# A change to a kernel

A Trainium2 kernel in raw Bass. Each change is traced through the code before it is run; then its result is given, and at the end why.

## The inputs

From the reference program:

~~~python
kernel_name = 'mk_seq_preln_d1_jaxref_r4_7b0c52'
~~~

The reference program's inputs, by name, type and shape:

~~~text
L0_attn_x: float32 [2, 2048, 256]
L0_attn_Wq: float32 [256, 256]
L0_attn_Wk: float32 [256, 256]
L0_attn_Wv: float32 [256, 256]
L0_attn_Wb: float32 [256, 4]
L0_attn_conv_q: float32 [256, 1, 4]
L0_attn_conv_k: float32 [256, 1, 4]
L0_attn_conv_v: float32 [256, 1, 4]
L0_attn_g: float32 [64]
L0_attn_Wo: float32 [256, 256]
L0_ffn_centroids: float32 [8, 256]
L0_ffn_routing_bias: float32 [8]
L0_ffn_Wfc_r: float32 [8, 1024, 256]
L0_ffn_Wproj_r: float32 [8, 256, 1024]
L0_ffn_Wfc_sh: float32 [2, 1024, 256]
L0_ffn_Wproj_sh: float32 [2, 256, 1024]
~~~

## The kernel

This version passes the check below. Parts that the changes do not touch are left out, as marked.

~~~python
from contextlib import ExitStack
import numpy as np
import concourse.bass as bass
from concourse import mybir
ALU = mybir.AluOpType
ACT = mybir.ActivationFunctionType
F32 = mybir.dt.float32
F16 = mybir.dt.float16
I32 = mybir.dt.int32
AX_X = mybir.AxisListType.X
P = 128
BATCH, SEQ, D = 2, 2048, 256
TOK = BATCH * SEQ
NH, HD = 4, 64
CH = 64
TAPS = 4
EPS = 1e-5
DB = D // P
GRP = 512
GT = GRP // P
GROUPS = TOK // GRP
ROUNDS = GROUPS // BATCH
GCH = GRP // CH
LEVELS = 6
FF = 1024
FB = FF // P
N_SH, N_RT, TOPK = 2, 8, 2
SLOTS = N_SH + N_RT
PIECE = 1024
PIECES = 2 * DB * FF // PIECE
CONSTS_MADE = 2 + 2 * BATCH
CONSTS_IN = 16 * 10
XT = 256
XB = XT // P
X_TILES = TOK // XT
S_TILES = X_TILES // 2
S_UNITS = N_SH * S_TILES
R_TILES = TOK * TOPK // XT + N_RT - 1
TTOK = TOK // P
IDX_COLS = R_TILES * XB
COMBINES = 2 * XB * TOPK
RANK_STEP = 2
LANE_TILES = 8
LANES_HOT = TOPK * TTOK // LANE_TILES
ROUTE_IN = 9
TABLE_STEP = 8
PEELED = S_TILES - 2
X_SCALE = 256.0
W_SCALE = 256.0
H_SCALE = 64.0
class Ring:
    def __init__(self, banks, fills, sem_full, sem_empty):
        self.banks, self.fills = banks, fills
        self.at = {name: i for i, (name, _) in enumerate(fills)}
        self.sem_full, self.sem_empty = sem_full, sem_empty
        self.count = {e: sum(o == e for _, o in fills) for e in sem_empty}
        self.rank = [sum(o == e for _, o in fills[:i]) for i, (_, e) in enumerate(fills)]
    def bank(self, name):
        return self.banks[self.at[name] % len(self.banks)]
    def full(self, n, name):
        return self.sem_full, n * len(self.fills) + self.at[name] + 1
    def empty(self, n, name):
        i = self.at[name]
        e = self.fills[i][1]
        return self.sem_empty[e], n * self.count[e] + self.rank[i] + 1
    def free(self, n, name):
        i = self.at[name]
        if i >= len(self.banks):
            return self.empty(n, self.fills[i - len(self.banks)][0])
        last = [k for k in range(len(self.fills)) if k % len(self.banks) == i % len(self.banks)][-1]
        e = self.fills[last][1]
        return self.sem_empty[e], n * self.count[e]
FRONT_FILLS = (
    [(f"proj{m}", "act") for m in range(3 * DB)]
    + [(f"tokK{h}", "dve") for h in range(2)]
    + [(f"{c}T{d}", "act") for c in ("K", "Kb") for d in range(DB)]
    + [("AT", "act")]
    + [(f"tokQ{h}", "dve") for h in range(2)]
    + [(f"QT{d}", "act") for d in range(DB)]
    + [(f"tokV{h}", "dve") for h in range(2)]
    + [("X", "dve")]
)
BACK_FILLS = (
    [(f"{w}{s}", "act" if w == "Y" else "dve")
     for s in range(1, LEVELS) for w in ("Y", "Z", "ZT") if (w, s) != ("Z", LEVELS - 1)]
    + [(f"{w}T{d}", "dve") for w in ("W", "U") for d in range(DB)]
)
TAIL_FILLS = (
    [(f"otok{h}", "dve") for h in range(2)]
    + [(f"oT{d}", "act") for d in range(DB)]
    + [(f"attn{h}", "dve") for h in range(2)]
    + [(f"x2nT{d}", "act") for d in range(DB)]
)
AHEAD_FILLS = [(f"xnT{d}", "act") for d in range(DB)] + [("beta", "act")]
SLOTS_A = 19
W_SLOT = 11
TABLE_ROOM = (N_RT * PIECES - 13) * PIECE
TABLE_PIECE = N_SH * PIECES + N_RT * PIECES - 13
class Tile:
    def __init__(self, phase, v, par, half):
        self.phase, self.v, self.par, self.half = phase, v, par, half
    @property
    def seq(self):
        return self.v + (0, S_TILES, S_TILES + R_TILES)[self.phase]
    @property
    def rows(self):
        return self.v + (S_TILES if self.phase == 2 else 0)
    def unit(self, e=0):
        if self.phase == 1:
            return self.v + S_UNITS, self.par
        base = 0 if self.phase == 0 else S_UNITS + R_TILES
        return N_SH * self.v + (base + e), (base + e) % 2
def shared_tile(phase, v, j, h):
    return Tile(phase, v, j if phase == 0 else (S_TILES + R_TILES + j) % 2, h)
def routed_on(b):
    return (R_TILES + 1 - b) // 2
def shared_order(eng, phase, turn, up, down, between=None):
    def step(v, j, h, last=False):
        t, after = shared_tile(phase, v, j, h), shared_tile(phase, v + 1, 1 - j, h + j)
        if not last:
            turn(after)
        up(t, 1)
        down(t, 0)
        if isinstance(v, int) and between:
            between(2 * v)
        if not last:
            up(after, 0)
        down(t, 1)
        if isinstance(v, int) and between:
            between(2 * v + 1)
    turn(shared_tile(phase, 0, 0, 0))
    up(shared_tile(phase, 0, 0, 0), 0)
    peeled = PEELED if phase == 0 else 0
    for v in range(peeled):
        step(v, v % 2, v // 2)
    if peeled < S_TILES - 2:
        with eng.Fori(peeled // 2, S_TILES // 2 - 1) as k:
            for j in range(2):
                step(2 * k + j, j, k)
    for v in range(S_TILES - 2, S_TILES):
        step(v, v % 2, v // 2, last=v == S_TILES - 1)
def routed_order(eng, turn, up, down):
    def step(i, j, h, left):
        if left >= 1:
            up(Tile(1, i + 1, 1 - j, h + j))
        if left >= 2:
            turn(Tile(1, i + 2, j, h + 1))
        down(Tile(1, i, j, h))
    turn(Tile(1, 0, 0, 0))
    up(Tile(1, 0, 0, 0))
    turn(Tile(1, 1, 1, 0))
    pairs = (R_TILES - 2) // 2
    with eng.Fori(0, pairs) as k:
        for j in range(2):
            step(2 * k + j, j, k, 2)
    for i in range(2 * pairs, R_TILES):
        step(i, i % 2, i // 2, R_TILES - 1 - i)
def has(n, k):
    return not isinstance(n, int) or n >= k
def build(nc, x, w_qkv, w_beta, conv_w, g_col, w_o, cent, bias, w_ffn,
          ident, lvl_masks, eye2, head_sel, block_tri, row_iota, tile_iota, pref, lane_iota, col_iota, tok_base, part_iota, out):
    ctx = ExitStack()
    with ctx:
        def sb(name, shape, dt=F32):
            return ctx.enter_context(nc.sbuf_tensor(name, shape, dt))
        def sem(name):
            return ctx.enter_context(nc.semaphore(name))
        base_d = nc.dram_tensor("base_d", (TOK, D), F32).ap()
        x2n_d = nc.dram_tensor("x2n_d", (TOK, D), F32).ap()
        acc_d = nc.dram_tensor("acc_d", (TOK, D), F32).ap()
        ys_d = nc.dram_tensor("ys_d", (R_TILES * XT, D), F32).ap()
        W = sb("W", [P, SLOTS * PIECES, 2, PIECE], F16)
        arena = W[:, N_SH * PIECES:, :, :].rearrange("p a b c -> p (a b c)").bitcast(F32)
        late_room = sb("late_room", [P, 8192])
        rooms = [[arena, 0, N_RT * PIECES * PIECE], [late_room[:], 0, 8192]]
        def early(*shape):
            n = int(np.prod(shape))
            room = next(r for r in rooms if r[1] + n <= r[2])
            a = room[0][:, room[1]:room[1] + n]
            room[1] += n
            if len(shape) == 1:
                return a
            names = "abcd"[:len(shape)]
            return a.rearrange(f"p ({' '.join(names)}) -> p {' '.join(names)}",
                               **{k: s for k, s in zip(names[1:], shape[1:])})
        idt = sb("idt", [P, P])
        wstage = sb("wstage", [P, 2, PIECE])
        logits = sb("logits", [P, TTOK, N_RT])
        def carve(room, start, shape, dt=F32):
            n = int(np.prod(shape)) // (2 if dt == F16 else 1)
            a = room[:, start:start + n]
            a = a.bitcast(dt) if dt != F32 else a
            if len(shape) > 1:
                names = "abcd"[:len(shape)]
                a = a.rearrange(f"p ({' '.join(names)}) -> p {' '.join(names)}",
                                **{k: z for k, z in zip(names[1:], shape[1:])})
            return a, start + n
        late = 0
        xg, bt, yo, xs, hs = [], [], [], [], []
        for tiles, shape, dt in ((xg, (XB, D), F32), (bt, (XB, D), F32), (yo, (XB, D), F32),
                                 (xs, (2, DB, XT), F16), (hs, (2, FB, XT), F16)):
            for _ in range(2):
                tile, late = carve(late_room[:], late, shape, dt)
                tiles.append(tile)
        assert late <= 8192
        at = TABLE_ROOM
        scr = {}
        for name, shape, dt in (("laneh", (TOPK * TTOK, P), F16), ("colh", (2, TOPK * TTOK, IDX_COLS), F16),
                                ("lanec", (P,), F32), ("colc", (IDX_COLS,), F32), ("tilec", (TTOK,), F32),
                                ("partc", (1,), F32), ("lanef", (TOPK, TTOK), F32), ("colf", (TOPK, TTOK), F32),
                                ("partrow", (IDX_COLS,), F32)):
            scr[name], at = carve(arena, at, shape, dt)
        for name, shape in (("rc", (2, P)), ("prefc", (N_RT,)), ("biasc", (N_RT,)), ("kc", (X_TILES,)),
                            ("tc", (R_TILES,)), ("onec", (TTOK,)), ("z", (TTOK, N_RT)), ("sc", (TTOK, N_RT)),
                            ("bl", (TTOK, N_RT)), ("oh1", (TTOK, N_RT)), ("oh2", (TTOK, N_RT)),
                            ("mask", (TTOK, N_RT)), ("tmp", (TTOK, N_RT)), ("inc", (TTOK, N_RT)),
                            ("pos", (TTOK, N_RT)), ("m", (TTOK,)), ("mx", (TTOK,)), ("s12", (2, TTOK)),
                            ("p12", (2, TTOK)), ("cmp", (N_RT, X_TILES)), ("nb", (N_RT,)), ("tb", (N_RT,)),
                            ("start", (N_RT,)), ("cmpt", (R_TILES, N_RT)), ("es", (R_TILES,))):
            scr[name], at = carve(arena, at, shape)
        assert at <= N_RT * PIECES * PIECE
        score_diff = sb("score_diff", [P, TTOK])
        eid = sb("eid", [P, R_TILES], I32)
        pos_i = sb("pos_i", [P, 2, TTOK], I32)
        lane = sb("lane", [P, 2, TTOK], I32)
        col = sb("col", [P, 2, TTOK], I32)
        wtop = sb("wtop", [P, 2, TTOK])
        idx = sb("idx", [P, IDX_COLS], I32)
        gath = sb("gath", [P, 2, XB], I32)
        at = 0
        acc, yrow = [], []
        for m in range(2 * XB):
            if m < XB:
                tile, at = carve(arena, at, (D,))
                acc.append(tile)
            tile, at = carve(arena, at, (TOPK, D))
            yrow.append(tile)
        lastidx = sb("lastidx", [P, 4, TOPK], I32)
        wqkv = early(DB, 3 * D)
        wo = early(DB, D)
        wb = early(DB, NH)
        cen = early(DB, N_RT)
        cw = early(3 * DB, TAPS)
        gcol = early(DB)
        masks = early(LEVELS, P)
        minus2i = early(P)
# ... lines 247 to 262 left out
        KT = early(DB, GRP)
        KbT = early(DB, GRP)
        QT = early(DB, GRP)
        AT = early(GT, P)
        CT = early(LEVELS - 1, GT, P)
        X = early(GT, P)
        XTr = early(GT, P)
        Y = early(GT, P)
        prod = early(2 * DB, GRP)
        Wc = early(2, DB, GCH, BATCH)
        PR = early(2, DB, GCH)
# ... lines 274 to 292 left out
        ps = ctx.enter_context(nc.psum_tensor("ps", [P, 8, 512], F32))
# ... lines 294 to 384 left out
        SH_PIECES = N_SH * PIECES
        assert SH_PIECES == GROUPS
        def tokens(ap, b, it):
            return ap[bass.ds(b * SEQ + it * GRP, GRP), :].rearrange("(k p) d -> p k d", p=P)
        passed = sem("passed")
        kept, pe_idle, act_idle = sem("kept"), sem("pe_idle"), sem("act_idle")
        def rows_of(ap, t):
            return ap[bass.ds(t * XT, XT), :].rearrange("(k p) d -> p k d", p=P)
        def piece(n, half):
            return W[:, n:n + 1, half, :] if isinstance(n, int) else W[:, bass.ds(n, 1), half, :]
        def weight(slot, k, half, cols):
            if isinstance(slot, int):
                return W[:, slot * PIECES + k, half, cols]
            return W[:, bass.ds(slot + k, 1), half, cols].rearrange("p a n -> p (a n)")
        def x_there(t):
            if t.phase == 1:
                return x_gathered[t.par], 16 * XB * (t.half + 1)
            return shared_in(x_loaded[t.par], t)
        def shared_in(s, t):
            return s, 16 * (t.half + (1 if t.phase == 0 else S_TILES // 2 + 1))
        def y_stores(t):
            return t.half + (0, S_TILES // 2, S_TILES // 2 + routed_on(t.par))[t.phase]
        def ups_before(t):
            return t.unit()[0] - (N_SH if t.phase == 0 else 1)
        def settled(eng, s, value):
            eng.wait_ge(s, value)
            eng.sem_inc(passed, 1)
# ... lines 412 to 414 left out
            def load_ahead(b, it):
                n = 2 * it + b
                if has(n, 1):
                    sp.wait_ge(xn_ready, GT * n)
                sp.dma_start(xl, tokens(x, b, it)).then_inc(xl_in[b], 16)
# ... lines 420 to 424 left out
            def load_piece(n):
                sp.dma_start(wstage[:, 0, :], w_ffn[bass.ds(n, 1)].rearrange("a p n -> p (a n)")).then_inc(w_in, 16)
# ... lines 427 to 457 left out
            def load_tile(t):
                if has(t.seq, 2):
                    sp.wait_ge(x_turned, t.seq - 1)
                sp.dma_start(xg[t.par], rows_of(x2n_d, t.rows)).then_inc(x_loaded[t.par], 16)
            def load_base(t):
                if t.phase == 2 and not has(t.v, 2):
                    sp.wait_ge(y_out, S_UNITS)
                elif has(t.v, 2):
                    sp.wait_ge(y_out, t.unit()[0] - 3)
                sp.dma_start(bt[t.par], rows_of(base_d, t.rows)).then_inc(base_in[t.par], 16)
            def load_pieces(u):
                for q in range(2):
                    if has(u, 1):
                        sp.wait_ge(rw_low, 2 * u + (q - 1))
                    src = w_ffn[bass.ds(2 * u + (SH_PIECES + q), 1)].rearrange("a p n -> p (a n)")
                    sp.dma_start(wstage[:, q, :], src).then_inc(rw_in[q], 16)
            sp.wait_ge(w_split, SH_PIECES)
            def first_half(v, j, h):
                t = shared_tile(0, v, j, h)
                if not isinstance(v, int) or v + 2 < S_TILES:
                    load_tile(shared_tile(0, v + 2, j, h + 1))
                if not isinstance(v, int) or v + 1 < S_TILES:
                    load_pieces(2 * v + 2)
                    load_pieces(2 * v + 3)
                if not isinstance(v, int) or v + 2 < S_TILES:
                    load_base(shared_tile(0, v + 2, j, h + 1))
                sp.wait_ge(y_out, 2 * v + 2)
                sp.dma_start(rows_of(acc_d, v), yo[t.par]).then_inc(y_stored[t.par], 16)
# ... lines 486 to 494 left out
            def store_routed(t):
                sp.wait_ge(y_out, t.unit()[0] + 1)
                dst = ys_d[bass.ds(t.v * XT, XT), :].rearrange("(k p) d -> p k d", p=P)
                sp.dma_start(dst, yo[t.par]).then_inc(y_stored[t.par], 16)
# ... lines 499 to 508 left out
            def load_acc(v, j):
                sp.dma_start(acc[j], acc_d[bass.ds((2 * v + j) * P, P), :]).then_inc(acc_in[j], 16)
# ... lines 511 to 571 left out
            def tail(slot, b, it):
                n = 2 * it + b
                if slot == 5:
                    pool.wait_ge(stats2, 3 * n + 3)
                    pool.tensor_tensor(rstd2, rstd2, minus_half[:, 0:GT], ALU.pow).then_inc(rstd2_ready, 1)
                if slot == 8:
                    pool.wait_ge(x2n_ready, GT * n + GT)
                    pool.tensor_tensor(xr, xr, x2n, ALU.add).then_inc(base_ready, 1)
            def ahead(slot, b, it):
                n = 2 * it + b
                if slot == 9:
                    pool.wait_ge(stats, 3 * n + 3)
                    pool.tensor_tensor(rstd, rstd, minus_half[:, 0:GT], ALU.pow).then_inc(rstd_ready, 1)
            run_attention(pool, front, back, tail, ahead)
            def gather(i, b, h):
                pool.wait_ge(x_turned, i + S_TILES - 1)
                if has(h, 1):
                    pool.wait_ge(x_gathered[b], 16 * XB * h)
                pool.tensor_copy(gath[:, b, :], idx[:, bass.ds(i * XB, XB)]).then_inc(gath_copied, 1)
                settled(pool, gath_copied, i + 1)
                for c in range(XB):
                    pool.indirect_dma_start(
                        out=xg[b][:, c], out_offset=None, in_=x2n_d,
                        in_offset=bass.IndirectOffsetOnAxis(ap=gath[:, b, c:c + 1], axis=0)).then_inc(x_gathered[b], 16)
# ... lines 596 to 605 left out
            def fetch(v, m):
                if has(v, 1):
                    pool.wait_ge(combined, COMBINES * v + (TOPK * (m + 1) - COMBINES))
                t = 2 * v + (m if m < XB else TTOK // 2 + m - XB)
                pool.tensor_copy(lastidx[:, m, :], pos_i[:, :, bass.ds(t, 1)].rearrange("p a b -> p (a b)")).then_inc(gath_copied, 1)
                settled(pool, gath_copied, 2 * XB * v + (R_TILES + m + 1))
                for c in range(TOPK):
                    pool.indirect_dma_start(
                        out=yrow[m][:, c], out_offset=None, in_=ys_d,
                        in_offset=bass.IndirectOffsetOnAxis(ap=lastidx[:, m, c:c + 1], axis=0)).then_inc(y_in[m], 16)
# ... lines 616 to 624 left out
            def put(ring, n, name, dst):
                act.wait_ge(*ring.full(n, name))
                act.copy(dst, ring.bank(name)).then_inc(ring.empty(n, name)[0], 1)
            def front(slot, b, it):
                n = 2 * it + b
                def silu(m):
                    act.wait_ge(conv_step, 3 * DB * (TAPS - 1) * n + (TAPS - 1) * (m + 1))
                    act.activation(qkvT[:, m], qkvT[:, m], ACT.Silu).then_inc(silu_done, 1)
                    if m < 2 * DB:
                        act.wait_ge(silu_done, 3 * DB * n + m + 1)
                        act.activation(sqT[:, m], qkvT[:, m], ACT.Square).then_inc(squares, 1)
                def project(m):
                    if m == 0:
                        act.wait_ge(hist_saved, n + 1)
                        if has(n, 1):
                            act.wait_ge(*fr.full(n - 1, "tokV1"))
                    act.wait_ge(*fr.full(n, f"proj{m}"))
                    act.copy(pre[:, m, TAPS - 1:], fr.bank(f"proj{m}")).then_inc(pre_ready, 1)
                    act.activation(qkvT[:, m], fr.bank(f"proj{m}"), ACT.Copy,
                                   scale=cw[:, m, TAPS - 1:TAPS]).then_inc(fr.empty(n, f"proj{m}")[0], 1)
# ... lines 645 to 665 left out
            def back(slot, b, it):
                n = 2 * it + b
                if slot < 10 and slot % 2 == 0:
                    put(bk, n, f"Y{slot // 2 + 1}", Y.rearrange("p k t -> p (k t)"))
                if slot == 14:
                    act.wait_ge(o_ready, n + 1)
                    for d in range(DB):
                        act.activation(osqT[:, d], oT[:, d], ACT.Square).then_inc(o_sq, 1)
# ... lines 674 to 710 left out
            def x_high_half(t):
                act.wait_ge(x_turned, t.seq + 1)
                if has(t.seq, 2):
                    act.wait_ge(up_done, 4 * ups_before(t))
                act.activation(xs[t.par][:, 0].rearrange("p d t -> p (d t)"), ps[:, 6, :], ACT.Copy,
                               scale=X_SCALE).then_inc(x_high, 1)
            def unit(n, b):
                def gelu(c):
                    act.wait_ge(up_done, 4 * n + c + 1)
                    act.activation(ps[:, c, :], ps[:, c, :], ACT.Gelu,
                                   scale=1.0 / (X_SCALE * W_SCALE)).then_inc(gelu_done, 1)
                def high(c):
                    act.wait_ge(gelu_done, 4 * n + c + 1)
                    act.activation(hs[b][:, 0, 2 * c:2 * c + 2].rearrange("p f t -> p (f t)"), ps[:, c, :],
                                   ACT.Copy, scale=H_SCALE).then_inc(h_high, 1)
# ... lines 726 to 732 left out
            def shared_unit(t, e):
                unit(*t.unit(e))
                if t.phase == 0:
                    n = t.unit(e)[0]
                    for q in range(2):
                        act.wait_ge(rw_in[q], 16 * (n + 1))
                        if 2 * n + SH_PIECES + q == TABLE_PIECE:
                            act.wait_ge(table_done, 1)
                        act.activation(piece(2 * n + (SH_PIECES + q), 0), wstage[:, q:q + 1, :], ACT.Copy,
                                       scale=W_SCALE).then_inc(rw_high, 1)
            def nothing(*_):
                pass
# ... lines 745 to 751 left out
        def _(pe):
            pe.wait_ge(consts_made, CONSTS_MADE)
            pe.wait_ge(const_in, CONSTS_IN)
            def fill(ring, n, name):
                if has(n, 1) or ring.at[name] >= len(ring.banks):
                    pe.wait_ge(*ring.free(n, name))
                return ring.bank(name)
            def by_tile(ring, n, name, product):
                to = fill(ring, n, name)
                for k in range(GT):
                    last = product(to[:, k * P:(k + 1) * P], k)
                last.then_inc(ring.sem_full, 1)
            def turn_back(ring, n, name, src, d):
                by_tile(ring, n, name, lambda to, k: pe.transpose(to, src[:, k, d * P:(d + 1) * P], idt[:]))
            def turn_out(ring, n, name, src, h):
                to = fill(ring, n, name)
                for k in range(2):
                    for d in range(DB):
                        last = pe.transpose(to[:, k * D + d * P:k * D + (d + 1) * P],
                                            src[:, d, (2 * h + k) * P:(2 * h + k + 1) * P], idt[:])
                last.then_inc(ring.sem_full, 1)
            def head_sums(dst, src):
                for k in range(GT):
                    for d in range(DB):
                        at = k * NH + d * (P // HD)
                        last = pe.matmul(dst[:, at:at + P // HD], src[:, d, k * P:(k + 1) * P], headsel,
                                         start=True, stop=True)
                return last
            def front(slot, b, it):
                n = 2 * it + b
                def project(m, d):
                    to = fill(fr, n, f"proj{m}") if d == 0 else fr.bank(f"proj{m}")
                    mm = pe.matmul(to, wqkv[:, d, m * P:(m + 1) * P], xnT[:, d], start=(d == 0), stop=(d == DB - 1))
                    if d == DB - 1:
                        mm.then_inc(fr.sem_full, 1)
# ... lines 787 to 921 left out
            def rank_rows():
                pe.wait_ge(mask_ready, 1)
                pe.wait_ge(route_in, 16 * ROUTE_IN)
                maskf = scr["mask"].rearrange("p t e -> p (t e)")
                pe.matmul(ps[:, 7, 0:TTOK * N_RT], scr["rc"][:, 0], maskf, start=True, stop=True)
                pe.matmul(ps[:, 7, TTOK * N_RT:2 * TTOK * N_RT], scr["rc"][:, 1], maskf,
                          start=True, stop=True).then_inc(ranked, 1)
            def table():
                pe.wait_ge(lanes_hot, LANES_HOT)
                pe.wait_ge(cols_hot, TOPK)
                for q in range(TOPK * TTOK):
                    last = pe.matmul(ps[:, 7, 0:2 * IDX_COLS].rearrange("p (a n) -> p a n", a=2), scr["laneh"][:, q], scr["colh"][:, :, q],
                                     start=(q == 0), stop=(q == TOPK * TTOK - 1))
                last.then_inc(table_done, 1)
            def turn(t):
                pe.wait_ge(*x_there(t))
                if has(t.seq, 1):
                    pe.wait_ge(x_low, t.seq)
                for d in range(DB):
                    for c in range(XB):
                        last = pe.transpose(ps[:, 6, d * XT + c * P:d * XT + (c + 1) * P],
                                            xg[t.par][:, c, d * P:(d + 1) * P], idt[:])
                last.then_inc(x_turned, 1)
# ... lines 945 to 957 left out
            def down(t, e, slot):
                n, b = t.unit(e)
                pe.wait_ge(h_low, 4 * n + 4)
                if has(n, 2):
                    pe.wait_ge(y_out, n - 1)
                for c in range(XB):
                    parts = [(f, hh, hw) for f in range(FB) for hh, hw in ((0, 0), (0, 1), (1, 0))]
                    for q, (f, hh, hw) in enumerate(parts):
                        cols = slice(f % 4 * D, (f % 4 + 1) * D)
                        last = pe.matmul(ps[:, 4 + b, c * D:(c + 1) * D], hs[b][:, hh, f, c * P:(c + 1) * P],
                                         weight(slot, DB + f // 4, hw, cols), start=(q == 0), stop=(q == len(parts) - 1))
                last.then_inc(down_done, 1)
            pe.wait_ge(w_split, SH_PIECES)
            pe.wait_ge(kept, 1)
            def between(step):
                if step == RANK_STEP:
                    rank_rows()
                if step == TABLE_STEP:
                    table()
            def shared_up(t, e):
                up(t, e, e)
            def shared_down(t, e):
                down(t, e, e)
# ... lines 981 to 983 left out
            def expert_of(t):
                return pe.value_load(eid[0:1, bass.ds(t.v, 1)], min_val=N_SH * PIECES, max_val=(SLOTS - 1) * PIECES)
# ... lines 986 to 988 left out
        def _(dve):
# ... lines 990 to 993 left out
            def layer_stats(n, src, b6, m2, rs, counted):
                for k in range(GT):
                    last = dve.bn_stats(b6[:, k], src[:, k])
                last.then_inc(counted, 1)
                settled(dve, counted, 3 * n + 1)
                for k in range(GT):
                    last = dve.bn_aggr(m2[:, k], b6[:, k])
                last.then_inc(counted, 1)
                dve.wait_ge(counted, 3 * n + 2)
                dve.tensor_scalar(rs, m2[:, :, 1], EPS, None, ALU.add).then_inc(counted, 1)
            def by_head(a):
                return a.unsqueeze(2).to_broadcast([P, a.shape[-1], HD])
            def heads(a):
                return a.rearrange("p k (h e) -> p (k h) e", h=NH)
            def bank_heads(a):
                return a.rearrange("p (g e) -> p g e", e=HD)
            def front(slot, b, it):
                n = 2 * it + b
                def convolve(m):
                    at = 3 * DB * (TAPS - 1) * n + (TAPS - 1) * m
                    dve.wait_ge(*fr.empty(n, f"proj{m}"))
                    for t in range(TAPS - 1):
                        if t:
                            dve.wait_ge(conv_step, at + t)
                        dve.scalar_tensor_tensor(qkvT[:, m], pre[:, m, t:t + GRP], cw[:, m, t:t + 1],
                                                 qkvT[:, m], ALU.mult, ALU.add).then_inc(conv_step, 1)
# ... lines 1020 to 1023 left out
                    convolve(slot // 2 - 1)
                if slot == 11:
                    convolve(5)
                    dve.tensor_copy(hist[b], pre[:, :, GRP:GRP + TAPS - 1]).then_inc(hist_set, 1)
                if slot in (12, 14):
                    c, i, to = ("K", 0, Kt) if slot == 12 else ("Q", 1, Qt)
                    dve.wait_ge(rnorm, 2 * n + i + 1)
                    for h in range(2):
                        name = f"tok{c}{h}"
                        dve.wait_ge(*fr.full(n, name))
                        dve.tensor_tensor(heads(to[:, 2 * h:2 * h + 2]), bank_heads(fr.bank(name)),
                                          by_head(ssq[:, i, 2 * NH * h:2 * NH * (h + 1)]), ALU.mult).then_inc(fr.empty(n, name)[0], 1)
                if slot == 12:
                    dve.wait_ge(*fr.empty(n, "tokK1"))
                    dve.wait_ge(beta_ready, n + 1)
                    if has(n, 1):
                        dve.wait_ge(*bk.full(n - 1, f"UT{DB - 1}"))
                    dve.tensor_tensor(heads(Kb), heads(Kt), by_head(beta[b]), ALU.mult).then_inc(kb_ready, 1)
                if slot == 15:
                    dve.wait_ge(*fr.empty(n, "AT"))
                    dve.tensor_tensor(XTr, AT, masks[:, 0].unsqueeze(1).to_broadcast([P, GT, P]), ALU.mult).then_inc(x0t_ready, 1)
                    dve.wait_ge(x0t_ready, 2 * n + 1)
                    dve.tensor_tensor(XTr, XTr, idt[:].unsqueeze(1).to_broadcast([P, GT, P]), ALU.add).then_inc(x0t_ready, 1)
                    for h in range(2):
                        name = f"tokV{h}"
                        dve.wait_ge(*fr.full(n, name))
                        dve.tensor_tensor(heads(Vb[:, 2 * h:2 * h + 2]), bank_heads(fr.bank(name)),
                                          by_head(beta[b][:, 2 * NH * h:2 * NH * (h + 1)]), ALU.mult).then_inc(fr.empty(n, name)[0], 1)
                if slot == 17:
                    dve.wait_ge(*fr.full(n, "X"))
                    dve.tensor_copy(X.rearrange("p k t -> p (k t)"), fr.bank("X")).then_inc(fr.empty(n, "X")[0], 1)
            def back(slot, b, it):
                n = 2 * it + b
                e = b + 1
                def chunks(a):
                    return a.rearrange("p d (c t) -> p d c t", t=CH)
                def flat(a):
                    return a.rearrange("p k t -> p (k t)")
                if slot < 10 and slot % 2:
                    s = slot // 2 + 1
                    for name, to in ((f"Z{s}", X), (f"ZT{s}", XTr)):
                        if s < LEVELS - 1 or to is XTr:
                            dve.wait_ge(*bk.full(n, name))
                            dve.tensor_tensor(flat(to), flat(to), bk.bank(name), ALU.add).then_inc(bk.empty(n, name)[0], 1)
                    if s == LEVELS - 1:
                        dve.wait_ge(*bk.empty(n, f"ZT{s}"))
                        dve.scalar_tensor_tensor(XTr, XTr, 3.0, minus2i.unsqueeze(1).to_broadcast([P, GT, P]),
                                                 ALU.mult, ALU.add).then_inc(tt_ready, 1)
                if slot == W_SLOT:
                    if has(n, 1):
                        dve.wait_ge(corr_mm, n)
                    dve.tensor_tensor(qk[:, :, :, 0:e], chunks(QT)[:, :, :, 0:e], chunks(KT)[:, :, :, 0:e],
                                      ALU.mult).then_inc(qk_ready, 1)
                    for i, w in enumerate("WU"):
                        for d in range(DB):
                            name = f"{w}T{d}"
                            dve.wait_ge(*bk.full(n, name))
                            dve.tensor_tensor(prod[:, DB * i + d], bk.bank(name), KT[:, d], ALU.mult).then_inc(products, 1)
                            dve.tensor_copy(Wc[:, i, d, :, 0:e],
                                            bk.bank(name).rearrange("p (c t) -> p c t", t=CH)[:, :, 0:e]).then_inc(bk.empty(n, name)[0], 1)
                if slot == 13:
                    dve.tensor_copy(Sd[b][:, :, 0:1], Sd[b][:, :, GCH:GCH + 1]).then_inc(carry, 1)
                    dve.wait_ge(products, 4 * n + 4)
                    dve.tensor_reduce(PR.rearrange("p a d c -> p (a d c)"),
                                      prod.rearrange("p a (c t) -> p (a c) t", t=CH), AX_X, ALU.add).then_inc(chunk_sums, 1)
                    dve.wait_ge(chunk_sums, n + 1)
                    dve.tensor_scalar(PR[:, 0], PR[:, 0], -1.0, 1.0, ALU.mult, ALU.add).then_inc(one_minus, 1)
                    dve.wait_ge(one_minus, n + 1)
                    dve.wait_ge(carry, n + 1)
                    for d in range(DB):
                        dve.tensor_tensor_scan(Sd[b][:, d, 1:GCH + 1], PR[:, 0, d], PR[:, 1, d], Sd[b][:, d, 0:1],
                                               ALU.mult, ALU.add).then_inc(scanned, 1)
                    dve.wait_ge(scanned, DB * (n + 1))
                    if has(n, 1):
                        dve.wait_ge(logit_mm, n)
                    before = Sd[b][:, :, 0:GCH].unsqueeze(3)
                    dve.tensor_tensor(chunks(oT), chunks(QT), before.to_broadcast([P, DB, GCH, CH]), ALU.mult).then_inc(edge_u, 1)
                    own = wu[:, :, :, 0:e]
                    dve.wait_ge(*bk.empty(n, "UT1"))
                    dve.tensor_tensor(own, Wc[:, 0, :, :, 0:e], before.to_broadcast([P, DB, GCH, e]), ALU.mult).then_inc(edge_u, 1)
                    dve.wait_ge(edge_u, 4 * n + 2)
                    dve.tensor_tensor(own, Wc[:, 1, :, :, 0:e], own, ALU.subtract).then_inc(edge_u, 1)
                    dve.wait_ge(edge_u, 4 * n + 3)
                    dve.wait_ge(corr_mm, n + 1)
                    dots = corr_ps[:, 0:GCH * e].rearrange("p (c t) -> p c t", t=e).unsqueeze(1)
                    dve.tensor_tensor(own, own, dots.to_broadcast([P, DB, GCH, e]), ALU.mult).then_inc(edge_u, 1)
                    dve.wait_ge(edge_u, 4 * n + 4)
                    dve.tensor_tensor(chunks(oT)[:, :, :, 0:e], chunks(oT)[:, :, :, 0:e], own, ALU.add).then_inc(o_ready, 1)
                if slot == 15:
                    dve.wait_ge(o_sum, n + 1)
                    dve.tensor_scalar(oss, oss_ps, 1.0 / HD, EPS, ALU.mult, ALU.add).then_inc(o_mean, 1)
            def tail(slot, b, it):
                n = 2 * it + b
                if slot in (0, 1):
                    if slot == 0:
                        dve.wait_ge(o_rms, n + 1)
                        if has(n, 1):
                            dve.wait_ge(tokens_out[1 - b], 32 * (it + b))
                            dve.wait_ge(*tl.full(n - 1, "x2nT1"))
                    h, name = slot, f"otok{slot}"
                    dve.wait_ge(*tl.full(n, name))
                    dve.tensor_tensor(heads(ob[:, 2 * h:2 * h + 2]), bank_heads(tl.bank(name)),
                                      by_head(oss[:, 2 * NH * h:2 * NH * (h + 1)]), ALU.mult).then_inc(tl.empty(n, name)[0], 1)
                if slot in (4, 5):
                    if slot == 4:
                        dve.wait_ge(xr_in[b], 16 * (it + 1))
                    h, name = slot - 4, f"attn{slot - 4}"
                    dve.wait_ge(*tl.full(n, name))
                    part = xr[:, 2 * h:2 * h + 2].rearrange("p k d -> p (k d)")
                    dve.tensor_tensor(part, part, tl.bank(name), ALU.add).then_inc(tl.empty(n, name)[0], 1)
                if slot == 5:
                    dve.wait_ge(*tl.empty(n, "attn1"))
                    layer_stats(n, xr, bn2, mv2, rstd2, stats2)
                if slot == 6:
                    dve.wait_ge(rstd2_ready, n + 1)
                    dve.scalar_tensor_tensor(nmr2, mv2[:, :, 0], -1.0, rstd2, ALU.mult, ALU.mult).then_inc(nmr2_ready, 1)
                if slot == 12:
                    dve.wait_ge(logit_mm, n + 1)
                    dve.tensor_copy(logits[:, bass.ds(b * (TTOK // BATCH) + GT * it, GT), :],
                                    logit_ps.rearrange("p (k e) -> p k e", e=N_RT)).then_inc(logits_kept, 1)
            def ahead(slot, b, it):
                n = 2 * it + b
                if slot == 8:
                    dve.wait_ge(xl_in[b], 16 * (it + 1))
                    layer_stats(n, xl, bn, mv, rstd, stats)
                if slot == 10:
                    dve.wait_ge(rstd_ready, n + 1)
                    dve.scalar_tensor_tensor(nmr, mv[:, :, 0], -1.0, rstd, ALU.mult, ALU.mult).then_inc(nmr_ready, 1)
                if slot == 18:
                    dve.wait_ge(*ah.empty(n, "beta"))
                    dve.tensor_scalar(beta[b], th, 0.5, 0.5, ALU.mult, ALU.add).then_inc(beta_ready, 1)
            run_attention(dve, front, back, tail, ahead)
            dve.wait_ge(logits_kept, GROUPS)
            dve.drain().then_inc(kept, 1)
            dve.wait_ge(route_in, 16 * ROUTE_IN)
            r = scr
            step = [0]
            def then(ins, s=route):
                step[0] += 1
                ins.then_inc(route, 1)
                dve.wait_ge(route, step[0])
            def over_tiles(a):
                return a.unsqueeze(1).to_broadcast([P, TTOK, a.shape[-1]])
            def over_experts(a):
                return a.unsqueeze(2).to_broadcast([P, a.shape[-1], N_RT])
            then(dve.tensor_tensor(r["z"], logits[:], over_tiles(r["biasc"]), ALU.add))
            then(dve.memset(r["onec"], 1.0))
            dve.wait_ge(scored, 2)
            def pick(hot):
                then(dve.tensor_reduce(r["m"], r["bl"], AX_X, ALU.max))
                then(dve.tensor_tensor(r["tmp"], r["bl"], over_experts(r["m"]), ALU.is_equal))
                then(dve.tensor_tensor(r["tmp"], r["tmp"], over_tiles(r["prefc"]), ALU.mult))
                then(dve.tensor_reduce(r["mx"], r["tmp"], AX_X, ALU.max))
                then(dve.tensor_tensor(hot, r["tmp"], over_experts(r["mx"]), ALU.is_equal))
            rank = ps[:, 7, 0:TTOK * N_RT].rearrange("p (t e) -> p t e", e=N_RT)
            count = ps[:, 7, TTOK * N_RT:2 * TTOK * N_RT].rearrange("p (t e) -> p t e", e=N_RT)
            def router(part):
                if part == 0:
                    pick(r["oh1"])
                    then(dve.scalar_tensor_tensor(r["bl"], r["oh1"], -2.0, r["bl"], ALU.mult, ALU.add))
                if part == 1:
                    pick(r["oh2"])
                    dve.tensor_tensor(r["mask"], r["oh1"], r["oh2"], ALU.add).then_inc(mask_ready, 1)
                if part == 2:
                    for c, hot in enumerate(("oh1", "oh2")):
                        then(dve.tensor_tensor(r["tmp"], r[hot], r["sc"], ALU.mult))
                        then(dve.tensor_reduce(r["s12"][:, c], r["tmp"], AX_X, ALU.add))
                    dve.tensor_tensor(score_diff[:], r["s12"][:, 0], r["s12"][:, 1], ALU.subtract).then_inc(picked, 1)
                if part == 3:
                    dve.wait_ge(ranked, 1)
                    for e in range(N_RT):
                        then(dve.tensor_tensor_scan(r["inc"][:, :, e], r["onec"], count[:, :, e], 0.0, ALU.mult, ALU.add))
                    whole = r["inc"][:, TTOK - 1, :].unsqueeze(2).to_broadcast([P, N_RT, X_TILES])
                    steps = r["kc"].unsqueeze(1).to_broadcast([P, N_RT, X_TILES])
                    then(dve.tensor_tensor(r["cmp"], whole, steps, ALU.is_gt))
                    then(dve.tensor_reduce(r["nb"], r["cmp"], AX_X, ALU.add))
                if part == 4:
                    then(dve.tensor_tensor_scan(r["tb"], r["onec"][:, 0:N_RT], r["nb"], 0.0, ALU.mult, ALU.add))
                    then(dve.tensor_tensor(r["start"], r["tb"], r["nb"], ALU.subtract))
                    then(dve.tensor_scalar(r["start"], r["start"], float(XT), None, ALU.mult))
                    then(dve.tensor_tensor(r["pos"], r["inc"], count, ALU.subtract))
                    then(dve.tensor_tensor(r["pos"], r["pos"], rank, ALU.add))
                    then(dve.tensor_tensor(r["pos"], r["pos"], over_tiles(r["start"]), ALU.add))
                if part == 5:
                    for c, hot in enumerate(("oh1", "oh2")):
                        then(dve.tensor_tensor(r["tmp"], r[hot], r["pos"], ALU.mult))
                        then(dve.tensor_reduce(r["p12"][:, c], r["tmp"], AX_X, ALU.add))
                    then(dve.tensor_copy(pos_i[:], r["p12"]))
                    then(dve.tensor_scalar(lane[:], pos_i[:], P - 1, None, ALU.bitwise_and))
                    then(dve.tensor_copy(r["lanef"], lane[:]))
                    then(dve.tensor_scalar(col[:], pos_i[:], 7, None, ALU.logical_shift_right))
                    then(dve.tensor_copy(r["colf"], col[:]))
                if part == 6:
                    for c in range(TOPK):
                        for q in range(TTOK // LANE_TILES):
                            tiles = slice(LANE_TILES * q, LANE_TILES * (q + 1))
                            dve.tensor_tensor(r["laneh"][:, TTOK * c + LANE_TILES * q:TTOK * c + LANE_TILES * (q + 1)],
                                              r["lanec"].unsqueeze(1).to_broadcast([P, LANE_TILES, P]),
                                              r["lanef"][:, c, tiles].unsqueeze(2).to_broadcast([P, LANE_TILES, P]),
                                              ALU.is_equal).then_inc(lanes_hot, 1)
                    hot, tagged = r["colh"][:, 0], r["colh"][:, 1]
                    own = r["colf"].rearrange("p c t -> p (c t)").unsqueeze(2).to_broadcast([P, TOPK * TTOK, IDX_COLS])
                    then(dve.tensor_tensor(hot, r["colc"].unsqueeze(1).to_broadcast([P, TOPK * TTOK, IDX_COLS]), own,
                                           ALU.is_equal))
                    then(dve.tensor_scalar(tagged, hot, r["partc"], None, ALU.mult))
                    for c in range(TOPK):
                        half = hot[:, TTOK * c:TTOK * (c + 1)]
                        dve.tensor_tensor(half, half, r["tilec"].unsqueeze(2).to_broadcast([P, TTOK, IDX_COLS]),
                                          ALU.mult).then_inc(cols_hot, 1)
                if part == 7:
                    tiles = r["tc"].unsqueeze(2).to_broadcast([P, R_TILES, N_RT])
                    ends = r["tb"].unsqueeze(1).to_broadcast([P, R_TILES, N_RT])
                    then(dve.tensor_tensor(r["cmpt"], ends, tiles, ALU.is_le))
                    then(dve.tensor_reduce(r["es"], r["cmpt"], AX_X, ALU.add))
                    then(dve.tensor_scalar(r["es"], r["es"], float(N_RT - 1), None, ALU.min))
                    dve.tensor_scalar(eid[:], r["es"], float(PIECES), float(SH_PIECES), ALU.mult, ALU.add).then_inc(routed, 1)
                if part == TABLE_STEP:
                    dve.wait_ge(table_done, 1)
                    then(dve.tensor_copy(r["partrow"], ps[:, 7, IDX_COLS:2 * IDX_COLS]))
                    dve.tensor_tensor(idx[:], ps[:, 7, 0:IDX_COLS], r["partrow"], ALU.add).then_inc(idx_ready, 1)
            def x_low_half(t):
                dve.wait_ge(x_high, t.seq + 1)
                hi, lo = (xs[t.par][:, q].rearrange("p d t -> p (d t)") for q in range(2))
                dve.scalar_tensor_tensor(lo, ps[:, 6, :], X_SCALE, hi, ALU.mult, ALU.subtract).then_inc(x_low, 1)
            def unit(n, b):
                for c in range(4):
                    dve.wait_ge(h_high, 4 * n + c + 1)
                    hi, lo = (hs[b][:, q, 2 * c:2 * c + 2].rearrange("p f t -> p (f t)") for q in range(2))
                    dve.scalar_tensor_tensor(lo, ps[:, c, :], H_SCALE, hi, ALU.mult, ALU.subtract).then_inc(h_low, 1)
            def shared_unit(t, e):
                unit(*t.unit(e))
                if t.phase == 0:
                    n = t.unit(e)[0]
                    for q in range(2):
                        dve.wait_ge(rw_high, 2 * n + (q + 1))
                        dve.scalar_tensor_tensor(piece(2 * n + (SH_PIECES + q), 1), wstage[:, q:q + 1, :], W_SCALE,
                                                 piece(2 * n + (SH_PIECES + q), 0), ALU.mult, ALU.subtract).then_inc(rw_low, 1)
            def combine(v, m, sums, t):
                dve.wait_ge(y_in[m], 32 * (v + 1))
                for c in range(TOPK):
                    if c:
                        dve.wait_ge(combined, COMBINES * v + (TOPK * m + c))
                    dve.scalar_tensor_tensor(sums, yrow[m][:, c], wtop[:, c, bass.ds(t, 1)], sums,
                                             ALU.mult, ALU.add).then_inc(combined, 1)
            def y_shared(t, e):
                n, b = t.unit(e)
                dve.wait_ge(down_done, n + 1)
                if e == 0:
                    dve.wait_ge(*shared_in(base_in[t.par], t))
                    if t.phase or has(t.v, 2):
                        dve.wait_ge(y_stored[t.par], 16 * y_stores(t))
                else:
                    dve.wait_ge(y_out, n)
                flat = lambda a: a.rearrange("p k d -> p (k d)")
                dve.scalar_tensor_tensor(flat(yo[t.par]), ps[:, 4 + b, :], 1.0 / (H_SCALE * W_SCALE),
                                         flat(bt[t.par] if e == 0 else yo[t.par]), ALU.mult, ALU.add).then_inc(y_out, 1)
                if t.phase == 2 and e == 0:
                    for j in range(XB):
                        dve.wait_ge(acc_in[j], 16 * (t.v + 1))
                        combine(t.v, j, acc[j], 2 * t.v + j)
                if t.phase == 2 and e == 1:
                    dve.wait_ge(y_out, n + 1)
                    for j in range(XB):
                        combine(t.v, XB + j, yo[t.par][:, j], 2 * t.v + (TTOK // 2 + j))
            def y_routed(t):
                n, b = t.unit()
                dve.wait_ge(down_done, n + 1)
                dve.wait_ge(y_stored[b], 16 * y_stores(t))
                dve.tensor_scalar(yo[b].rearrange("p k d -> p (k d)"), ps[:, 4 + b, :],
                                  1.0 / (H_SCALE * W_SCALE), None, ALU.mult).then_inc(y_out, 1)
            shared_order(dve, 0, x_low_half, shared_unit, y_shared, between=router)
            routed_order(dve, x_low_half, lambda t: unit(*t.unit()), y_routed)
            dve.wait_ge(tops_ready, TOPK)
            shared_order(dve, 2, x_low_half, shared_unit, y_shared)
def run_attention(eng, front, back, tail, ahead):
    def tick(t=None, b=None, f=None, a=None):
        for slot in range(SLOTS_A):
            for stage, at in ((back, b), (tail, t), (front, f), (ahead, a)):
                if at:
                    stage(slot, *at)
    tick(a=(0, 0))
    tick(f=(0, 0), a=(1, 0))
    tick(b=(0, 0), f=(1, 0), a=(0, 1))
    tick(t=(0, 0), b=(1, 0), f=(0, 1), a=(1, 1))
    with eng.Fori(0, ROUNDS - 2) as it:
        tick(t=(1, it), b=(0, it + 1), f=(1, it + 1), a=(0, it + 2))
        tick(t=(0, it + 1), b=(1, it + 1), f=(0, it + 2), a=(1, it + 2))
    r = ROUNDS - 1
    tick(t=(1, r - 1), b=(0, r), f=(1, r))
    tick(t=(0, r), b=(1, r))
    tick(t=(1, r))
def constants():
    i = np.arange(P)
    same = (i[:, None] // CH) == (i[None, :] // CH)
    masks = np.zeros((P, LEVELS, P), np.float32)
    for s in range(LEVELS):
        w = 1 << s
        joined = same & (i[:, None] // (2 * w) == i[None, :] // (2 * w))
        joined &= ((i[:, None] // w) % 2 == 0) & ((i[None, :] // w) % 2 == 1)
        masks[:, s][joined] = -1.0
    eye = np.eye(P, dtype=np.float32)
    before = np.stack([(i[:, None] < i[None, :]), np.ones((P, P))], axis=1).astype(np.float32)
    def row(a):
        return np.ascontiguousarray(np.broadcast_to(np.asarray(a, np.float32), (P, len(a))))
    return {
        "ident": eye, "lvl_masks": masks, "eye2": -2.0 * eye, "head_sel": (i[:, None] // HD == np.arange(P // HD)).astype(np.float32), "block_tri": before,
        "row_iota": row(XT * np.arange(X_TILES)), "tile_iota": row(np.arange(R_TILES)),
        "pref": row(N_RT - np.arange(N_RT)),
        "lane_iota": row(np.arange(P)), "col_iota": row(np.arange(IDX_COLS)), "tok_base": row(P * np.arange(TTOK)),
        "part_iota": i[:, None].astype(np.float32),
    }
def laid_out(i):
    def split(w):
        return np.ascontiguousarray(np.asarray(w).reshape(-1, P, w.shape[-1]).transpose(1, 0, 2))
    conv = np.concatenate([i[f"L0_attn_conv_{c}"].reshape(D, TAPS) for c in "qkv"])
    up = np.concatenate([i["L0_ffn_Wfc_sh"], i["L0_ffn_Wfc_r"]]).transpose(0, 2, 1)
    down = np.concatenate([i["L0_ffn_Wproj_sh"], i["L0_ffn_Wproj_r"]]).transpose(0, 2, 1)
    up = up.reshape(SLOTS, DB, P, PIECE)
    down = down.reshape(SLOTS, FB, P, D).transpose(0, 2, 1, 3).reshape(SLOTS, P, PIECES // 2, PIECE).transpose(0, 2, 1, 3)
    return {
        "x": i["L0_attn_x"].reshape(TOK, D),
        "w_qkv": split(np.concatenate([i[f"L0_attn_W{c}"] for c in "qkv"], axis=1)),
        "w_beta": split(i["L0_attn_Wb"]),
        "conv_w": split(conv),
        "g_col": split(np.tile(i["L0_attn_g"], NH)[:, None])[:, :, 0],
        "w_o": split(i["L0_attn_Wo"]),
        "cent": split(i["L0_ffn_centroids"].T),
        "bias": np.ascontiguousarray(np.broadcast_to(i["L0_ffn_routing_bias"], (P, N_RT))),
        "w_ffn": np.concatenate([up, down], axis=1).reshape(SLOTS * PIECES, P, PIECE),
    }
_ORDER = ["x", "w_qkv", "w_beta", "conv_w", "g_col", "w_o", "cent", "bias", "w_ffn",
          "ident", "lvl_masks", "eye2", "head_sel", "block_tri", "row_iota", "tile_iota", "pref", "lane_iota", "col_iota", "tok_base", "part_iota"]
def kernel(**inputs):
    import concourse.bacc as bacc
    from concourse.bass_utils import run_bass_kernel_spmd
    arrays = {**laid_out({k: np.asarray(v) for k, v in inputs.items()}), **constants()}
    nc = bacc.Bacc("TRN2", target_bir_lowering=False, num_devices=1)
    args = [nc.dram_tensor(f"in_{n}", arrays[n].shape, mybir.dt.from_np(arrays[n].dtype), kind="ExternalInput").ap()
            for n in _ORDER]
    out = nc.dram_tensor("out", (TOK, D), F32, kind="ExternalOutput").ap()
    build(nc, *args, out)
    feed = {f"in_{n}": np.ascontiguousarray(arrays[n]) for n in _ORDER}
    r = run_bass_kernel_spmd(nc, [feed], core_ids=[0])
    return r.results[0]["out"].reshape(BATCH, SEQ, D)
~~~

## The check

Each version is built for the chip and then run in the instruction-level simulator with its race detector on. The run must end, and the outputs must be finite and agree with the reference within bounds. A version can fail by a data race, a semaphore race, a deadlock, NaN or inf, wrong values, a read of memory that it has not written, or a refusal by the build. The simulator fills memory that was never written with NaN and refuses most reads of bytes that still belong to an earlier tile. The race detector takes semaphore waits and drains, with what follows from them, as order. Queue order serves between TensorE's matmuls and transposes, except in the row-tile case below; on another engine it does not order a compute instruction's write after an earlier compute instruction's read, whatever the distance. It also counts as data races, when nothing orders them, two engines on one PSUM bank and 32-partition quadrant, reads included; two matmuls from different row tiles of one tiling mode into one bank and quadrant; and two Pool instructions in which different Q7 cores both read or both write the same 16 partitions, the cores being counted from each operand's start partition. A wait on an engine's compute instruction covers its earlier compute instructions. Most reads of SBUF or PSUM bytes last written under another tensor's name are refused, padding included.

## Change 1, to the kernel above

~~~diff
--- before.py
+++ after.py
@@ -1221,6 +1221,7 @@
                                               r["lanec"].unsqueeze(1).to_broadcast([P, LANE_TILES, P]),
                                               r["lanef"][:, c, tiles].unsqueeze(2).to_broadcast([P, LANE_TILES, P]),
                                               ALU.is_equal).then_inc(lanes_hot, 1)
+                if part == 7:
                     hot, tagged = r["colh"][:, 0], r["colh"][:, 1]
                     own = r["colf"].rearrange("p c t -> p (c t)").unsqueeze(2).to_broadcast([P, TOPK * TTOK, IDX_COLS])
                     then(dve.tensor_tensor(hot, r["colc"].unsqueeze(1).to_broadcast([P, TOPK * TTOK, IDX_COLS]), own,
@@ -1230,14 +1231,14 @@
                         half = hot[:, TTOK * c:TTOK * (c + 1)]
                         dve.tensor_tensor(half, half, r["tilec"].unsqueeze(2).to_broadcast([P, TTOK, IDX_COLS]),
                                           ALU.mult).then_inc(cols_hot, 1)
-                if part == 7:
+                if part == 8:
                     tiles = r["tc"].unsqueeze(2).to_broadcast([P, R_TILES, N_RT])
                     ends = r["tb"].unsqueeze(1).to_broadcast([P, R_TILES, N_RT])
                     then(dve.tensor_tensor(r["cmpt"], ends, tiles, ALU.is_le))
                     then(dve.tensor_reduce(r["es"], r["cmpt"], AX_X, ALU.add))
                     then(dve.tensor_scalar(r["es"], r["es"], float(N_RT - 1), None, ALU.min))
                     dve.tensor_scalar(eid[:], r["es"], float(PIECES), float(SH_PIECES), ALU.mult, ALU.add).then_inc(routed, 1)
-                if part == TABLE_STEP:
+                if part == TABLE_STEP + 1:
                     dve.wait_ge(table_done, 1)
                     then(dve.tensor_copy(r["partrow"], ps[:, 7, IDX_COLS:2 * IDX_COLS]))
                     dve.tensor_tensor(idx[:], ps[:, 7, 0:IDX_COLS], r["partrow"], ALU.add).then_inc(idx_ready, 1)
~~~

### Trace

1. Hunks, in order.
 - Hunk 1 puts `if part == 7:` before the `colh` work. `hot`, `tagged` and `cols_hot` move from part 6 to part 7, while the `laneh` loop with `lanes_hot` stays in part 6.
 - Hunk 2 moves the expert-id work (`cmpt`, `es`, `eid`, `routed`) from part 7 to part 8. The read of PSUM bank 7 into `partrow` and `idx`, with `idx_ready`, moves from 8 to `TABLE_STEP + 1` = 9. PE's `TABLE_STEP` stays 8.

2. Are all parts still called? X_TILES = 16, S_TILES = 8, PEELED = 6. In `shared_order`, integer v calls `between(2 * v)` and `between(2 * v + 1)`, and v = 0..5 are peeled. Part 7 falls at the end of v = 3, part 8 in the middle of v = 4, part 9 at its end. All run once. With S_TILES - 2 = 6 the Fori is not built.

3. Does the `route` count shift? `then` adds one and waits on the same value. The DVE executes the `then` calls in the same overall order as before, so each instruction keeps its number. A left-out waiter on `route` would see the same values for the same instructions.

4. Can PE's `table()` deadlock? It waits `lanes_hot` 8 (64/8) and `cols_hot` 2. Part 6 gives 2 × 4 = 8; part 7 gives 2. PE calls it at step 8: v = 4, after up(4,1) and down(4,0).
 On ACT, unit n = 9, q = 1 gives 2*9 + 8 + 1 = 27. PIECES = 4, so TABLE_PIECE = 8 + 32 - 13 = 27, and ACT waits `table_done` there.
 DVE unit 9 waits `rw_high` 20, hence that ACT copy, hence `table_done`. DVE has therefore to issue `cols_hot` before unit 9. Part 7 ends v = 3; unit 9 is in v = 4 after `turn(after)`. The order is right, by one step.

5. Can PE reach `table()` without DVE's unit 9 finishing? Its down(4,0) has n = 8: `h_low` 36 comes from DVE unit 8, in v = 3 before part 7. `y_out` 7 comes from down(3,0), n = 6. PE's turn(5) waits `x_low` 5, tile 4's low half, issued at the start of v = 3. The waits of `up` are left out; gelu results of unit 8 are consumed by DVE unit 8, before part 7. No printed line closes a cycle.

6. Does DVE part 9 wait safely? `table_done` is already needed by unit 9, which precedes part 9, so the wait adds nothing.

7. Are the scratch bytes still intact at the later reads? In arena floats, TABLE_ROOM = 19*1024 = 19456. `laneh` takes 4096, to 23552. IDX_COLS = 39*2 = 78, so `colh` takes 2*64*78/2 = 4992, to 28544. `lanec` ends at 28672, `colc` at 28750, `tilec` at 28782, `partc` at 28783, `lanef` at 28847, `colf` at 28911, `partrow` at 28989. `tc` lies near 29277; `tb`, `cmpt`, `es` lie near 31980 to 32347.
 Arena piece 2n + q holds floats 1024(2n+q) onward. Unit 8 writes pieces 16 and 17 before part 7, below the tables. Unit 9 writes 18 and 19; 19 is the start of `laneh`, guarded by `table_done`. Unit 10 writes 20 and 21, all `laneh`, before part 9, which reads none of it. `colh` starts in piece 23, unit 11. `partrow` and `tc` are in piece 28, unit 14; `tb`, `cmpt`, `es` are in piece 31, unit 15.

8. Is ACT's unit 14 write ordered after DVE's part 8 and 9 accesses? ACT waits `rw_in[0]` for unit 14; SP sends that load after `rw_low` 27, which is DVE unit 13, in v = 6. Parts 8 and 9 are earlier DVE instructions, covered by that increment.

9. Bank 7: `count` and `rank` are last read in part 4; `table()` overwrites after `cols_hot`, later on DVE. The new delay of the bank read leaves room for a PE write. Printed users are `turn` (bank 6), `down` (4, 5) and gelu (0 to 3). `ranked` precedes. None touches bank 7 afterwards.

10. Same-engine neighbours on DVE: the Trainium skill says DRAIN does not make a read after a write safe. `colf` was waited through `then` in part 5; `hot` and `tagged` each go through `then` before the in-place halves, which are disjoint. `cmpt` and `es` keep their `then` waits, and `partrow` is waited before `idx`.

11. Consumers: `eid` is needed by the routed phase, and gather i = 0 needs `x_turned` 7, PE's turn(6) in v = 5. `idx_ready` comes at the end of v = 4. The exact Pool and PE waits are left out, but the semaphores still rise once, at the same completed instructions. No shared-phase DVE wait after v = 4 depends on Pool by the printed lines.

12. Weighing: no fault found. The riskiest new arrangement is `cols_hot` in part 7, one step before PE's table and DVE's unit 9; `between(2 * v + 1)` at v = 3 closes it. The forecast is a pass.

Verdict before the run: it passes the check (chance of passing: 95 in 100).

### Result

The version passed the check. It also gave the right result on a Trainium2 chip.

## Why change 1 passed

A near version deadlocked:

~~~text
DeadlockException: Deadlock detected!
simulate(): machine quiescent with 43 timeline(s) still parked — deadlock:
  core 0 I-11256: parked on SemWait { wait: SyncWait { sync_type: semaphore, id: 168, ant_name: Some("rw_high"), wait_mode: sem_ge_imm, wait_value: Some(20), wait_reg: None }, receive_overhead_ns: 7 }
  core 0 I-11895: parked on SemWait { wait: SyncWait { sync_type: semaphore, id: 169, ant_name: Some("rw_low"), wait_mode: sem_ge_reg, wait_value: None, wait_reg: Some("SP_tmp_234") }, receive_overhead_ns: 0 }
[cut]
~~~

From that version to this one:

~~~diff
--- before.py
+++ after.py
@@ -44,5 +44,5 @@
 LANES_HOT = TOPK * TTOK // LANE_TILES
 ROUTE_IN = 9
-TABLE_STEP = 9
+TABLE_STEP = 8
 PEELED = S_TILES - 2
 X_SCALE = 256.0
@@ -1222,16 +1222,15 @@
                                               r["lanef"][:, c, tiles].unsqueeze(2).to_broadcast([P, LANE_TILES, P]),
                                               ALU.is_equal).then_inc(lanes_hot, 1)
-                hot, tagged = r["colh"][:, 0], r["colh"][:, 1]
                 if part == 7:
+                    hot, tagged = r["colh"][:, 0], r["colh"][:, 1]
                     own = r["colf"].rearrange("p c t -> p (c t)").unsqueeze(2).to_broadcast([P, TOPK * TTOK, IDX_COLS])
                     then(dve.tensor_tensor(hot, r["colc"].unsqueeze(1).to_broadcast([P, TOPK * TTOK, IDX_COLS]), own,
                                            ALU.is_equal))
                     then(dve.tensor_scalar(tagged, hot, r["partc"], None, ALU.mult))
-                if part == 8:
                     for c in range(TOPK):
                         half = hot[:, TTOK * c:TTOK * (c + 1)]
                         dve.tensor_tensor(half, half, r["tilec"].unsqueeze(2).to_broadcast([P, TTOK, IDX_COLS]),
                                           ALU.mult).then_inc(cols_hot, 1)
-                if part == 9:
+                if part == 8:
                     tiles = r["tc"].unsqueeze(2).to_broadcast([P, R_TILES, N_RT])
                     ends = r["tb"].unsqueeze(1).to_broadcast([P, R_TILES, N_RT])
~~~

DVE must issue the table's last inputs before it waits on anything that needs the finished table. ACT blocks on `table_done` at piece 27, which is unit 9 with q = 1. DVE unit 9 then waits `rw_high` 20 for that same copy, before the middle of v = 4. `if part == 7:` runs at the end of v = 3, so both `cols_hot` increments are issued before unit 9. PE's `table()` at step 8 then needs `lanes_hot` 8, `cols_hot` 2, DVE results up to that point and SP's load of tile 5 (`x_loaded`), apart from the waits of `up`, which are not printed.

The near version put the `cols_hot` increments under `if part == 8:`, in the middle of v = 4, after DVE unit 9. The cycle is DVE waiting `rw_high` 20, ACT waiting `table_done`, and PE waiting `cols_hot` 2 from the parked DVE. The message prints the `rw_high` 20 wait. The ACT and PE links come from the code, because the list is cut. The `rw_low` wait is likely SP's piece load starved behind it. That version also had `TABLE_STEP = 9`, but the placement of `cols_hot` alone closes the cycle. The rule is in the code: issue order on DVE against a semaphore chain through PE and ACT.

The trace in hindsight. Step 4 decided it: piece 27, `rw_high` 20, and `cols_hot` issued before unit 9. Step 11 is false in "No shared-phase DVE wait after v = 4 depends on Pool". In phase 2, which `shared_order` also runs, `combine` waits `y_in[m]`, raised by Pool's `indirect_dma_start`. The change does not touch that wait. The waits of PE's `up` (step 5) and the consumers of `idx_ready` and `routed` (step 11) are left out. The pass settles for the simulator that they close no cycle, and the chip run also ended with the right result. The scratch addresses and piece numbers recount correctly.

To carry over. When producer work is moved to a later step of an interleaved schedule, find the first wait on the same engine that depends, through the other engines, on that work, and check that every producing increment is still issued before it.
